# Key selection done once per pair of tiles, with a reordered round for each parity, a double-width k_sel, and mx_ps and m_sel moved

A Trainium2 kernel in raw Bass, reviewed for correctness before it was run.

## The reference

~~~python
import numpy as np
import jax
import jax.numpy as jnp
def _softmax(x, axis=-1):
    return jax.nn.softmax(x, axis=axis)
def _gelu(x):
    return jax.nn.gelu(x, approximate=True)
def _silu(x):
    return jax.nn.silu(x)
def _sigmoid(x):
    return jax.nn.sigmoid(x)
def _layernorm(x, axis=-1, eps=1e-05):
    m = jnp.mean(x, axis=axis, keepdims=True)
    v = jnp.var(x, axis=axis, keepdims=True)
    return (x - m) / jnp.sqrt(v + eps)
def _scatter_add(tgt, idx, src, axis=0):
    return tgt.at[idx].add(src)
def _segment_sum(src, seg, n):
    return jax.ops.segment_sum(src, seg, n)
kernel_name = 'mk_adj_preln_d2_adj_r2_c309c0'
def setup_inputs(seed: int=0):
    np.random.seed(seed)
    _w = jnp.asarray
    def _rec_inputs():
        import jax
        import jax.numpy as jnp
        _gk = jax.random.key(seed)
        x = -0.000929 + 1 * jax.random.normal(jax.random.fold_in(_gk, 1), (8192, 128), jnp.float32)
        _a = jax.random.bernoulli(jax.random.fold_in(_gk, 2), 0.000976562, (8192, 8192))
        adj = _a.astype(jnp.int32)
        return (x, adj)
    x, adj = _rec_inputs()
    def _L0_gnn_setup():
        import jax, jax.numpy as jnp
        import numpy as np
        N = 4096
        IN_F = 128
        N_HID = 64
        OUT_F = 128
        NEG = -9000000000000000.0
        def _xavier(key, shape, gain=1.414):
            fan_in, fan_out = shape
            a = gain * np.sqrt(6.0 / (fan_in + fan_out))
            return jax.random.uniform(key, shape, jnp.float32, -a, a)
        key = jax.random.key(seed)
        k_h, k_adj, k_ws, k_wt, k_wc = jax.random.split(key, 5)
        h = jax.random.normal(k_h, (N, IN_F), dtype=jnp.float32)
        adj = jax.random.randint(k_adj, (N, N), 0, 2, dtype=jnp.int32)
        Ws = _xavier(k_ws, (IN_F, N_HID))
        Wt = _xavier(k_wt, (IN_F, N_HID))
        Wc = _xavier(k_wc, (IN_F, OUT_F))
        return {'h': h, 'adj': adj, 'Ws': Ws, 'Wt': Wt, 'Wc': Wc}
    _L0_gnn_all = _L0_gnn_setup()
    _L0_gnn_in = {k: v for k, v in _L0_gnn_all.items() if k in ('Ws', 'Wt', 'Wc')}
    del _L0_gnn_all
    def _L1_gnn_setup():
        import jax, jax.numpy as jnp
        import numpy as np
        N = 4096
        IN_F = 128
        OUT_F = 128
        ALPHA = 0.2
        NEG_INF = -9000000000000000.0
        key = jax.random.key(seed)
        k1, k2, k3, k4 = jax.random.split(key, 4)
        h = jax.random.normal(k1, (N, IN_F), dtype=jnp.float32)
        adj = jax.random.randint(k2, (N, N), 0, 2, dtype=jnp.int32)
        W = jax.random.normal(k3, (IN_F, OUT_F), dtype=jnp.float32) * (1.0 / np.sqrt(IN_F))
        limit = 1.414 * np.sqrt(6.0 / (2 * OUT_F + 1))
        a = jax.random.uniform(k4, (2 * OUT_F, 1), dtype=jnp.float32, minval=-limit, maxval=limit)
        return {'h': h, 'adj': adj, 'W': W, 'a': a}
    _L1_gnn_all = _L1_gnn_setup()
    _L1_gnn_in = {k: v for k, v in _L1_gnn_all.items() if k in ('W', 'a')}
    del _L1_gnn_all
    return {'x': x, 'adj': adj, 'L0_gnn_Ws': _L0_gnn_in['Ws'], 'L0_gnn_Wt': _L0_gnn_in['Wt'], 'L0_gnn_Wc': _L0_gnn_in['Wc'], 'L1_gnn_W': _L1_gnn_in['W'], 'L1_gnn_a': _L1_gnn_in['a']}
def reference(x, adj, L0_gnn_Ws, L0_gnn_Wt, L0_gnn_Wc, L1_gnn_W, L1_gnn_a):
    import jax
    import jax.numpy as jnp
    def _L0_gnn_ref(h, adj, Ws, Wt, Wc):
        import jax, jax.numpy as jnp
        import numpy as np
        N = 4096
        IN_F = 128
        N_HID = 64
        OUT_F = 128
        NEG = -9000000000000000.0
        def _xavier(key, shape, gain=1.414):
            fan_in, fan_out = shape
            a = gain * np.sqrt(6.0 / (fan_in + fan_out))
            return jax.random.uniform(key, shape, jnp.float32, -a, a)
        Whs = h @ Ws
        Wht = h @ Wt
        e = jnp.einsum('nh,mh->nm', Whs, Wht)
        z = jnp.where(adj > 0, e, jnp.asarray(NEG, e.dtype))
        alpha = jax.nn.softmax(z, axis=-1)
        Whc = h @ Wc
        h_prime = alpha @ Whc
        return h_prime
    def _L1_gnn_ref(h, adj, W, a):
        import jax, jax.numpy as jnp
        import numpy as np
        N = 4096
        IN_F = 128
        OUT_F = 128
        ALPHA = 0.2
        NEG_INF = -9000000000000000.0
        Wh = h @ W
        a1 = a[:OUT_F, 0]
        a2 = a[OUT_F:, 0]
        s1 = Wh @ a1
        s2 = Wh @ a2
        e = jax.nn.leaky_relu(s1[:, None] + s2[None, :], negative_slope=ALPHA)
        masked = jnp.where(adj > 0, e, NEG_INF)
        attention = jax.nn.softmax(masked, axis=1)
        h_prime = attention @ Wh
        return jax.nn.elu(h_prime)
    h = jnp.maximum(_layernorm(x, axis=-1), 0.0)
    x = x + _L0_gnn_ref(h, adj, L0_gnn_Ws, L0_gnn_Wt, L0_gnn_Wc)
    h = jnp.maximum(_layernorm(x, axis=-1), 0.0)
    x = x + _L1_gnn_ref(h, adj, L1_gnn_W, L1_gnn_a)
    return x
_drawn_inputs = setup_inputs
def setup_inputs(seed=0):
    import zlib
    import numpy as np
    out = dict(_drawn_inputs(seed))
    spreads = {}
    factors = {}
    for name, (base, spread) in spreads.items():
        noise = np.random.default_rng([zlib.crc32(name.encode()), seed]).standard_normal(out[name].shape)
        drawn = base * np.exp(spread * noise) if base else spread * noise
        out[name] = jnp.asarray(drawn.astype(out[name].dtype))
    for name, factor in factors.items():
        out[name] = (out[name] * factor).astype(out[name].dtype)
    return out
~~~

## The kernel before

This version passed the check below.

Parts that the change does not touch are left out, as marked.

~~~python
import math
from contextlib import ExitStack
import numpy as np
import concourse.bass as bass
from concourse import mybir
F32 = mybir.dt.float32
F16 = mybir.dt.float16
BF16 = mybir.dt.bfloat16
F8 = mybir.dt.float8e4
I32 = mybir.dt.int32
U32 = mybir.dt.uint32
ALU = mybir.AluOpType
ACT = mybir.ActivationFunctionType
AX_X = mybir.AxisListType.X
P = 128
D = 128
NHID = 64
STEPS = 8
LAG = 10
PRE = 16.0
SCORE = PRE * PRE
OFF = float(2 ** 53)
LOWEST = -3.0e38
FLOOR = -float(2 ** 40)
SLOPE = 0.2
SHIFT = 50.0
UNIT = 2.0 ** -90
NONE = 2.0 ** 84
DEPTH = 30.0
EPS = 1e-5
S2_LIMIT = 4.5
S1_LIMIT = 40.0
W_LIMIT = 4.0
BD = 32.0
VW = D + 1
MASK_LEAD = 2
SLOT = 32
QB = P // SLOT
XW = D + 4
BENT = (6, 7)
TOP_LIMIT = float(2 ** 50)
def gnn_kernel(nc, x, xB, adj, adjB, Ws, Wt, Wc, W1, a1, out, x_mid, sel, sel_pick):
    N = x.shape[0]
    TILES = N // P
    CW = N // STEPS
    MW = 2 * CW
    MCH = N // MW
    GW = 4 * P
    GROUPS = N // GW
    NB = TILES
    SB = NB // QB
    QCH = NB // 4
    assert CW == 2 * GW and TILES == 64 and D == P
    with ExitStack() as ctx:
        def sb(name, shape, dt):
            return ctx.enter_context(nc.sbuf_tensor(name, shape, dt))
        def pb(name, shape, dt):
            return ctx.enter_context(nc.psum_tensor(name, shape, dt))
        def sem(name):
            return ctx.enter_context(nc.semaphore(name))
        arena = sb("arena", [P, 6 * N], F32)
        def part(start, words, dt=F32):
            view = arena[:, start:start + words]
            return view if dt == F32 else view.bitcast(dt)
        ADJ, VALS, KP, QQ, MASK, CC, POSX, VS, PT, K2, MS, END, TOP = (
            0, 8192, 16384, 20480, 28672, 32768, 34816, 36864, 40992, 43040, 44064, 45088, 46080)
        y_rows = part(ADJ, N).rearrange("p (t d) -> p t d", d=D)
        c_vals = part(VALS, 8192, F16).rearrange("p (b v) -> p b v", v=2 * D)
        kp = part(KP, 4096, F16).rearrange("p (b k) -> p b k", k=2 * NHID)
        cq_hi = part(QQ, 4096, F16)
        cq_lo = part(QQ + 4096, 4096, F16)
        MASK_AT = (MASK, MASK + 2048, ADJ + 4096, ADJ + 6144)
        mask_8 = [part(at, 2048, F8).rearrange("p (b n) -> p b n", n=P) for at in MASK_AT]
        mask_u = [part(at, 2048, U32).rearrange("p (b w) -> p b w", w=P // 4) for at in MASK_AT]
        pick = part(CC, 1024, F8).rearrange("p (u b s) -> p u b s", u=2, s=SLOT)
        pick_w = part(CC, 1024, F16).rearrange("p (u n) -> p u n", u=2)
        posx = part(POSX, NB // 2, F16)
        pos_top = part(POSX + NB // 2, NB // 2, F16)
        v_sel = part(VS, 2 * SB * VW).rearrange("p (r s v) -> p r s v", r=2, v=VW)
        p_T = part(PT, 2048)
        k_sel = part(K2, 1024, F16)
        m_sel = part(MS, 1024, F16).rearrange("p (u s w) -> p u s w", u=2, w=P // 2)
        m_sel8 = part(MS, 1024, F8).rearrange("p (r s n) -> p r s n", r=2, n=P)
        assert VS + 2 * SB * VW <= PT and END <= TOP
        ind_raw = part(TOP + 2048, NB)
        row_max = part(TOP + 2048 + NB, NB)
        mx_b = part(TOP + 2304, P)
        mean_rows = [part(at, 65, BF16)[:, 0:VW] for at in (END, TOP + 2560)]
        mean_left = part(END + 65, P)
        no_edge = part(TOP + 2432, 2 * TILES).rearrange("p (k t) -> p k t", k=2)
        tri_f = part(TOP + 2560, P)
        tri = part(TOP + 2688, P // 2, F16)
        off_i = part(TOP + 2752, P // 2, BF16)
        ones_b = part(TOP + 2816, P // 2, BF16)
        slot_i = part(TOP + 2880, SLOT, I32)
        slots = part(TOP + 2912, SLOT // 2, F16)
        ind = part(TOP + 2992, NB // 2, F16)
        wv = part(VALS, NB * XW, F16).rearrange("p (b l v) -> p b l v", l=2, v=XW)
        assert NB * XW <= QQ - VALS
        r_row = part(QQ, N)
        bdv = part(MASK, 2 * 4 * XW).rearrange("p (r i v) -> p r i v", r=2, v=XW)
        ca_rep = part(MASK + 8 * XW, 2 * P).rearrange("p (k n) -> p k n", k=2)
        x1_sel = part(VS, 2 * SB * XW).rearrange("p (r s v) -> p r s v", r=2, v=XW)
        W1A = VS + 2 * SB * XW
        w_raw = [part(at, 2048).rearrange("p (s n) -> p s n", n=P) for at in (W1A, 5120)]
        w_msk = part(W1A + 2048, 4096).rearrange("p (r s n) -> p r s n", r=2, n=P)
        assert W1A + 6144 <= TOP + 2304 and 5120 + 2048 <= VALS
        m_in = part(MASK + 2048, 1024, F16).rearrange("p (r n) -> p r n", r=2)
        m_in8 = part(MASK + 2048, 1024, F8).rearrange("p (r s n) -> p r s n", r=2, n=P)
        tot = part(0, STEPS * VW).rearrange("p (n v) -> p n v", v=VW)
# ... lines 111 to 115 left out
        off_sb = part(3 * N, N // 4, BF16).rearrange("p (b n) -> p b n", b=4)
        vals = part(3 * N + N // 4, N, F16).rearrange("p (t v) -> p t v", v=2 * D)
        QK = 4 * N + N // 4
        qk = part(QK, 3 * N // 2, F16).rearrange("p (k n) -> p k n", k=3)
        q_hi, q_lo, k_hl = qk[:, 0, :], qk[:, 1, :], qk[:, 2, :]
        s_row = part(QK, N)
        p_hi = part(5 * N + 3 * N // 4, N // 8, F16).rearrange("p (r n) -> p r n", r=4)
        p_lo = part(5 * N + 7 * N // 8, N // 8, F16).rearrange("p (r n) -> p r n", r=4)
        ga_rep = part(QK + N, 2 * P).rearrange("p (k n) -> p k n", k=2)
        x_all = [part(at, N).rearrange("p (t d) -> p t d", d=D) for at in (VS, ADJ, N, N)]
        X_LOADS = (1, None, 2, 3)
        h_sb = [part(at, 2 * GW).rearrange("p (b n) -> p b n", b=2) for at in (TOP, TOP, 0, 0)]
        hT_sb = [part(at + 2 * GW, 2 * GW).rearrange("p (b n) -> p b n", b=2) for at in (TOP, TOP, 0, 0)]
        a_reps = [None, ca_rep, None, ga_rep]
        x_midB = x_mid.rearrange("(p t) d -> p t d", p=P)
        SPANS = [((0, 16), (16, 32), (32, 64)), ((0, 48), (48, 64)), ((0, TILES),), ((0, TILES),)]
        BEFORE = [0, 3, 5, 6]
        EARLY = 2
        PREFIX_AT = (11, 15)
# ... lines 135 to 164 left out
        stat = sb("stat", [P, TILES, 6], F32)
        ps = pb("ps", [P, 8, GW], F32)
        sc_ps = ps[:, 0:4, :].rearrange("p (b h) n -> p b (h n)", b=2)
        tr_ps = ps[:, 4:6, :]
        ac_ps = ps[:, 6:8, :]
        aux_ps = sc_ps[:, 0, :]
        chk_ps = ps[:, 7, :]
        vs_ps = [ps[:, 2 * b:2 * b + 2, :].rearrange("p h (i c) -> p (h i) c", c=GW // 2)[:, :, 0:D + 2] for b in range(2)]
        row_ps = [ps[:, 6 + b, :] for b in range(2)]
        v_ps = [ac_ps[:, b, :] for b in range(2)]
        KV = NHID + D
        ctr_ps = [ps[:, b, :] for b in range(2)]
        cq_ps = [ps[:, 2 + b, :] for b in range(2)]
        kv_ps = [ps[:, 4 + 2 * b:6 + 2 * b, :].rearrange("p h (i c) -> p (h i) c", c=GW // 2)[:, :, 0:KV] for b in range(2)]
        s_ps = [ps[:, q, :] for q in range(4)]
        kg_ps = ps[:, 4, :]
        vg_ps = ps[:, 5, :]
        mg_ps = ps[:, 6, :]
        pre_ps = ps[:, 6, 0:NB]
        early_ps = ps[:, 6, KV:KV + NB]
        pv_ps = ps[:, 7, 0:VW]
        mx_ps = ps[:, 7, 256:256 + P]
        xg_ps = [ps[:, b, 0:3 * XW] for b in range(3)]
        xv_ps = [ps[:, 3 + b, 0:VW] for b in range(2)]
        dve_chain = sem("dve_chain")
        settled = sem("settled")
        pe_settled = sem("pe_settled")
        moments = sem("moments")
        w_in = sem("w_in")
        xall_in = [sem(f"xall_in{q}") for q in range(4)]
        ident0 = sem("ident0")
# ... lines 196 to 298 left out
        PREP = TILES // 4
        HALF = STEPS // 2
        BATCHES = [(j, 0, STEPS) for j in range(STEPS - 1)] + [(STEPS - 1, 0, HALF), (STEPS - 1, HALF, STEPS)]
        NGRP = 4
        def wait(eng, s, value):
            if not (isinstance(value, int) and value <= 0):
                eng.wait_ge(s, value)
        def within(t, lo, hi):
            return not isinstance(t, int) or lo <= t < hi
        def tile_sweep(eng, step, fetched=True):
# ... lines 309 to 356 left out
        def _(sp):
# ... lines 358 to 372 left out
            def store_y(t, b):
                sp.wait_ge(y_ready, t + 1)
                sp.dma_start(x_midB[:, bass.ds(t, 1), :].rearrange("p o d -> p (o d)"),
                             y_rows[:, bass.ds(t, 1), :].rearrange("p o d -> p (o d)")).then_inc(y_out[b], 16)
            def store_mask(t, b):
                sp.wait_ge(m_evac, t * 4 + 4)
                sp.dma_start(sel[bass.ds(t, 1), :, :].rearrange("o p n -> p (o n)"),
                             m_sel[:, b, :, :].rearrange("p s w -> p (s w)")).then_inc(m_out[b], 16)
            def store_pick(t, b):
                sp.wait_ge(pick_ready, t + 1)
                sp.dma_start(sel_pick[bass.ds(t, 1), :, :].rearrange("o p n -> p (o n)"), pick_w[:, b, :]
                             ).then_inc(pick_out[b], 16)
# ... lines 385 to 436 left out
            def layer_io(layer):
                base = layer * TILES
                src, dst = (x, x_mid) if layer == 0 else (x_mid, out)
                def row_io(t, b, load_adj=True, load_x=True, store=True):
# ... lines 441 to 450 left out
                    if store:
                        sp.dma_start(dst[bass.ts(t - 3, P), :], y_t[:, 1 - b, :]).then_inc(g_y_out[1 - b], 16)
                row_io(0, 0, load_x=False, store=False)
                row_io(1, 1, store=False)
# ... lines 455 to 474 left out
        def _(pool):
# ... lines 476 to 481 left out
            nc.gpsimd.affine_select(out=tri_f[:, :], in_=tri_f[:, :], compare_op=ALU.is_ge, fill=0.0,
                                    base=0, pattern=[[1, P]], channel_multiplier=-1).then_inc(const_pool, 1)
            nc.gpsimd.iota(slot_i[:, :], pattern=[[1, SLOT]], base=1, channel_multiplier=0).then_inc(const_pool, 1)
            nc.gpsimd.memset(ones_b[:, :], 1.0).then_inc(const_pool, 1)
            nc.gpsimd.memset(bounds[:, :], 0.0).then_inc(const_pool, 1)
            def make_h(G, b, mode):
# ... lines 488 to 493 left out
                else:
                    pool.wait_ge(y_ready, (G + 1) * NGRP)
                wait(pool, hT_ps_ready, mode * PREP + G - 1)
                for i, tile in enumerate(tiles):
# ... lines 498 to 537 left out
        def _(pe):
            pe.wait_ge(ident_ready, 1)
            def transpose_h(G, b, mode):
                base = mode * PREP
                dst = ctr_ps[b] if mode == 0 else tr_ps[:, b, :]
                pe.wait_ge(h_ready, G + base + 1)
                if mode < 2:
                    pe.wait_ge(h_pool, G + base + 1)
                wait(pe, hT_ready, G + base - 1)
                for i in range(NGRP):
                    last = nc.tensor.transpose(dst[:, i * P:(i + 1) * P],
                                               h_sb[mode][:, b, i * P:(i + 1) * P], ident[:, :])
                last.then_inc(hT_ps_ready, 1)
            def prefix(t, dst):
                pe.wait_ge(ind_ready, t + 1)
                if dst is pre_ps:
                    wait(pe, m_evac, t * 4)
                nc.tensor.matmul(dst, tri[:, :], ind[:, :], start=True, stop=True).then_inc(pre_ready, 1)
            def project(G, b, base, mode):
                pe.wait_ge(hT_ready, G + base + 1)
                wait(pe, proj_lo, G + base - 1)
                hT = hT_sb[mode][:, b, :]
                if mode == 0 and G in PREFIX_AT:
                    prefix(PREFIX_AT.index(G), early_ps)
                if mode == 0:
                    nc.tensor.matmul(cq_ps[b], w_sb[:, 0, :], hT, start=True, stop=True)
                    for i in range(NGRP):
# ... lines 565 to 572 left out
                elif mode == 2:
                    nc.tensor.matmul(sc_ps[:, b, 0:GW], w_sb[:, 0, :], hT, start=True, stop=True)
                    nc.tensor.matmul(sc_ps[:, b, GW:2 * GW], w_sb[:, 1, :], hT, start=True, stop=True)
                else:
                    nc.tensor.matmul(sc_ps[:, b, 0:GW], wa_rep[:, 1, :], hT, start=True, stop=True)
                    for i in range(NGRP):
                        nc.tensor.matmul(sc_ps[:, b, GW + i:GW + i + 1], hT[:, i * P:(i + 1) * P],
                                         wa_rep[:, 0, 0:1], start=True, stop=True)
                for i in range(NGRP if mode >= 2 else 0):
# ... lines 582 to 584 left out
            def prepare(mode):
# ... lines 586 to 590 left out
                for b in range(2):
                    if mode == 1 and b == 1:
                        pe.wait_ge(y_ready, TILES)
                    project(b, b, base, mode)
                    transpose_h(b + 2, b, mode)
# ... lines 596 to 600 left out
                project(PREP - 1, 1, base, mode)
            def turn_weights(k, dst):
                pe.wait_ge(w_in, 112 * (k + 1))
                nc.tensor.transpose(dst[:, 0:P], w_sb[:, 0, :], ident[:, :]).then_inc(wT_ps, 1)
            def score_vectors(k, dst):
                pe.wait_ge(wT_ready, k + 1)
                nc.tensor.matmul(dst[:, P:3 * P], w_sb[:, 2, :],
                                 a_reps[2 * k + 1][:, :, :].rearrange("p k n -> p (k n)"),
                                 start=True, stop=True).then_inc(wa_ps, 1)
            def settle():
                pe.sem_inc(pe_settled, 1)
            def pick_keys(t, b, g):
                wait(pe, k_evac, t * 4 + g)
                settle()
                for k in range(SB):
                    last = nc.tensor.matmul(kg_ps[:, k * SLOT:(k + 1) * SLOT], kp[:, g * SB + k, :],
                                            pick[:, b, g * SB + k, :], start=True, stop=True)
                last.then_inc(kg_done, 1)
            def pick_values(t, b, g):
                wait(pe, v_evac, t * 4 + g)
                settle()
                for s in range(4):
                    for l in range(2):
                        for j in range(QB):
                            k = (g * 4 + s) * QB + j
                            last = nc.tensor.matmul(vg_ps[j * SLOT:(j + 1) * SLOT, s * D:(s + 1) * D],
                                                    pick[:, b, k, :], c_vals[:, k, l * D:(l + 1) * D],
                                                    start=(l == 0), stop=(l == 1), skip_group_check=True)
                last.then_inc(vg_done, 1)
            def pick_mask(t, b, q):
                if q == 0:
                    pe.wait_ge(pick_ready, t + 1)
                wait(pe, m_evac, t * 4 + q)
                settle()
                mask = mask_8[t if isinstance(t, int) and t < 4 else b]
                for s in range(4):
                    for j in range(QB):
                        k = (q * 4 + s) * QB + j
                        last = nc.tensor.matmul(mg_ps[j * SLOT:(j + 1) * SLOT, s * P:(s + 1) * P],
                                                pick[:, b, k, :], mask[:, k, :],
                                                start=True, stop=True, skip_group_check=True)
                last.then_inc(mg_done, 1)
            def scores(t, b, q):
                pe.wait_ge(k_evac, t * 4 + (q + 1))
                pe.wait_ge(m_evac, t * 4 + (q + 1))
                wait(pe, p_done, t * 2 + (q // 2 - 1))
                settle()
                dst = s_ps[q]
                nc.tensor.matmul(dst, off_i, m_sel8[:, b, 4 * q:4 * q + 4, :].rearrange("p s n -> p (s n)"),
                                 start=True, stop=False, skip_group_check=True)
                for k in range(4):
                    at = (4 * q + k) * P
                    for n, rows in enumerate((cq_hi, cq_lo)):
                        last = nc.tensor.matmul(dst[:, k * P:(k + 1) * P], k_sel[:, at:at + P],
                                                rows[:, bass.ts(t, P)], start=False, stop=(n == 1),
                                                skip_group_check=True)
                last.then_inc(sc_done, 1)
            def turn_maximum(t):
                pe.wait_ge(mx_ready, t + 1)
                wait(pe, y_ready, t - 1)
                nc.tensor.transpose(mx_ps, mx_b[:, :], ident[:, :]).then_inc(mx_turned, 1)
            def weigh(t, b, g):
                pe.wait_ge(p_done, t * 2 + (g // 2 + 1))
                pe.wait_ge(v_evac, t * 4 + (g + 1))
                if g == 0:
                    wait(pe, y_ready, t)
                    pe.wait_ge(top_done, min(t + 2, TILES) if isinstance(t, int) else t + 2)
                    nc.tensor.matmul(pv_ps, ones_b[:, :], mean_rows[0], start=True, stop=False, skip_group_check=True)
                for k in range(4):
                    s = 4 * g + k
                    last = nc.tensor.matmul(pv_ps, p_T[:, s * P:(s + 1) * P], v_sel[:, b, s, :],
                                            start=False, stop=(s == SB - 1), skip_group_check=True)
                last.then_inc(pv_done, 1)
            def tile_step(i, b):
                e, a, c, d, cb = i - 1, i - 2, i - 3, i - 4, 1 - b
                if isinstance(i, int) and i == 2:
                    pe.wait_ge(mean_ready, 1)
                if isinstance(i, int) and i == 4:
                    pe.wait_ge(rows_ready, 1)
                if isinstance(i, int) and i == TILES + 2:
                    pe.wait_ge(m_evac, TILES * 4)
                    turn_weights(0, mg_ps)
                if isinstance(i, int) and i == TILES + 3:
                    score_vectors(0, mg_ps)
                if there(i, 3):
                    scores(c, cb, 3)
                    pick_values(c, cb, 2)
                if there(i, 2):
                    pick_mask(a, b, 2)
                    pick_keys(a, b, 1)
                if there(i, 3):
                    pick_values(c, cb, 3)
                if there(i, 2):
                    pick_mask(a, b, 3)
                if there(i, 3):
                    turn_maximum(c)
                if there(i, 2):
                    pick_keys(a, b, 2)
                    pick_values(a, b, 0)
                if within(i, EARLY + 1, TILES + 1):
                    prefix(e, pre_ps)
                if there(i, 4):
                    for g in range(4):
                        weigh(d, b, g)
                if there(i, 2):
                    pick_keys(a, b, 3)
                    scores(a, b, 0)
                    pick_values(a, b, 1)
                if there(i, 1):
                    pick_mask(e, cb, 0)
                if there(i, 2):
                    scores(a, b, 1)
                if there(i, 1):
                    pick_keys(e, cb, 0)
                    pick_mask(e, cb, 1)
                if there(i, 2):
                    scores(a, b, 2)
            pe.wait_ge(const_dve, 1)
            prepare(0)
            pe.wait_ge(mean_rep, 1)
            nc.tensor.matmul(aux_ps[:, 0:P], rep[:, 1, :], w_sb[:, 2, :], start=True, stop=True).then_inc(mean_ps, 1)
            pe.wait_ge(proj_lo, PREP)
            tile_sweep(pe, tile_step)
            pe.wait_ge(k_evac, TILES * 4)
            pe.wait_ge(v_evac, TILES * 4)
            pe.wait_ge(wa_ready, 1)
            prepare(1)
            def pick_rows(t, b, g):
                if g == 0:
                    pe.wait_ge(pick_ld[b], (t - b) * 8 + 16)
                wait(pe, xg_evac, t * 6 + (g - 2))
                for s in range(3 * g, min(3 * g + 3, SB)):
                    for l in range(2):
                        for j in range(QB):
                            at = (s - 3 * g) * XW
                            last = nc.tensor.matmul(xg_ps[g % 3][j * SLOT:(j + 1) * SLOT, at:at + XW],
                                                    pick[:, b, s * QB + j, :], wv[:, s * QB + j, l, :],
                                                    start=(l == 0), stop=(l == 1), skip_group_check=True)
                last.then_inc(xg_done, 1)
# ... lines 740 to 751 left out
            def weigh_rows(t, b, h):
# ... lines 753 to 757 left out
                for s in range(8 * h, 8 * h + 8):
                    last = nc.tensor.matmul(xv_ps[b], w_msk[:, b, s, :], x1_sel[:, b, s, 0:VW],
                                            start=False, stop=(s == SB - 1), skip_group_check=True)
                last.then_inc(xv_done, 1)
            def selected_keys():
# ... lines 763 to 838 left out
        def _(act):
# ... lines 840 to 864 left out
            def high_parts(G, b, base, mode):
# ... lines 866 to 868 left out
                if mode == 0:
# ... lines 870 to 872 left out
                    nc.scalar.activation(c_vals[:, tiles, 0:D],
                                         kv_ps[b][:, :, NHID:KV], ACT.Copy).then_inc(proj_hi, 1)
                    return
                if mode == 2:
# ... lines 877 to 880 left out
                nc.scalar.activation(vals[:, tiles, 0:D],
                                     v_ps[b].rearrange("p (i d) -> p i d", d=D), ACT.Copy).then_inc(proj_hi, 1)
            def deviations(mode, k):
                at = slice(*SPANS[mode][k])
                act.wait_ge(var_ready, BEFORE[mode] + k + 1)
                nc.scalar.activation(rstd[:, 0, at], rstd[:, 1, at], ACT.Sqrt).then_inc(std_ready, 1)
            def rows(G, mode):
# ... lines 888 to 892 left out
                else:
                    act.wait_ge(y_ready, (G + 1) * NGRP)
                make_h(G, G % 2, mode)
            def second_preparation():
# ... lines 897 to 947 left out
                    else:
                        high_parts(G, b, base, mode)
                group(0, 0, True)
                group(1, 1, True)
                group_sweep(act, mode, lambda G, b: group(G, b, True))
                group(PREP - 2, 0, False)
                group(PREP - 1, 1, False)
            def take_keys(t, g):
                act.wait_ge(kg_done, t * 4 + (g + 1))
                nc.scalar.activation(k_sel[:, g * GW:(g + 1) * GW], kg_ps, ACT.Copy).then_inc(k_evac, 1)
            def take_values(t, b, g):
                act.wait_ge(vg_done, t * 4 + (g + 1))
                wait(act, pv_done, t * 4 + (g - 7))
                nc.scalar.activation(v_sel[:, b, 4 * g:4 * g + 4, 0:D],
                                     vg_ps.rearrange("p (s v) -> p s v", v=D), ACT.Copy).then_inc(v_evac, 1)
            def take_mask(t, b, q):
                act.wait_ge(mg_done, t * 4 + (q + 1))
                if q == 0:
                    wait(act, m_out[b], (t - b) * 8)
                act.sem_inc(evac_settled, 1)
                nc.scalar.activation(m_sel8[:, b, 4 * q:4 * q + 4, :].rearrange("p s n -> p (s n)"), mg_ps,
                                     ACT.Copy, bias=-1.0, saturate=False).then_inc(m_evac, 1)
            def exps(t, h):
                act.wait_ge(max_done, t + 1)
                wait(act, pv_done, t * 4 + (2 * h - 2))
                nc.scalar.activation(p_T[:, h * 1024:(h + 1) * 1024],
                                     ps[:, 2 * h:2 * h + 2, :].rearrange("p b n -> p (b n)"), ACT.Exp,
                                     bias=neg_max[:, 0:1], scale=1.0 / SCORE).then_inc(p_done, 1)
            def tile_step(i, b):
                e, a, c, cb = i - 1, i - 2, i - 3, 1 - b
                if there(i, 3):
                    take_values(c, cb, 2)
                if there(i, 2):
                    take_mask(a, b, 2)
                    take_keys(a, 1)
                if there(i, 3):
                    take_values(c, cb, 3)
                if there(i, 2):
                    take_mask(a, b, 3)
                    take_keys(a, 2)
                if there(i, 3):
                    exps(c, 0)
                if there(i, 2):
                    take_values(a, b, 0)
                    take_keys(a, 3)
                if there(i, 3):
                    exps(c, 1)
                if there(i, 2):
                    take_values(a, b, 1)
                if there(i, 1):
                    take_mask(e, cb, 0)
                    take_keys(e, 0)
                    take_mask(e, cb, 1)
            first_preparation()
            tile_sweep(act, tile_step)
            second_preparation()
            def take_rows(t, b, g):
                act.wait_ge(xg_done, t * 6 + (g + 1))
                n = min(3, SB - 3 * g)
                nc.scalar.activation(x1_sel[:, b, 3 * g:3 * g + n, :].rearrange("p s v -> p (s v)"),
                                     xg_ps[g % 3][:, 0:n * XW], ACT.Copy).then_inc(xg_evac, 1)
            for g in range(6):
                take_rows(0, 0, g)
# ... lines 1011 to 1026 left out
            def take_sum(t, b, u, batch):
                act.wait_ge(xv_done, t * 2 + 2)
                if u == 0:
                    wait(act, h8_ready, batch)
                nc.scalar.activation(tot[:, u, :], xv_ps[b], ACT.Copy).then_inc(tot_in, 1)
            def exp_h(j):
                at = slice(*BATCHES[j][1:])
                act.wait_ge(h8_ready, j + 1)
                nc.scalar.activation(e8[:, at, :], y8[:, at, :], ACT.Exp).then_inc(h8_exp, 1)
            def selected_keys():
                def step(j, u):
# ... lines 1038 to 1042 left out
                    if u:
                        take_sum(t - 1, 1 - u % 2, u - 1, j)
                    elif not isinstance(j, int) or j:
                        take_sum(t - 1, 1, STEPS - 1, j - 1)
                    if u == 1 and (not isinstance(j, int) or j):
# ... lines 1048 to 1066 left out
            def layer_steps(layer):
                base = layer * TILES
                def step(t, b, c):
# ... lines 1070 to 1073 left out
                    for i in range(2):
                        q = 2 * c + i
                        g = tau * GROUPS + (q - 2 * LAG)
                        if back(t, b, q)[3]:
                            act.wait_ge(tr_ready, g + 1)
                            wait(act, g_pv_done, g - 3)
                            nc.scalar.activation(p_hi[:, q % 4, :], tr_ps[:, i, :], ACT.Copy).then_inc(hi_done, 1)
                        if there and i == 0:
                            if c == 0:
# ... lines 1083 to 1115 left out
        def _(dve):
# ... lines 1117 to 1233 left out
            def indicate(t, b, h):
                for c in (2 * h, 2 * h + 1):
                    if isinstance(t, int) and t < 4:
                        dve.wait_ge((adj_in if t < 2 else adj_early)[b][c], 16)
                    else:
                        dve.wait_ge(adj_in[b][c], (t - b) * 8)
                at = slice(2 * h * QCH, (2 * h + 2) * QCH)
                mask = mask_u[t if isinstance(t, int) and t < 4 else b]
                nc.vector.reduce_max(ind_raw[:, at], mask[:, at, :], AX_X).then_inc(ind_max, 1)
                if h == 1:
                    dve.wait_ge(ind_max, t * 2 + 2)
                    nc.vector.tensor_scalar(ind[:, :], ind_raw, 0.0, None, ALU.is_gt).then_inc(ind_ready, 1)
            def place(t, src):
                dve.wait_ge(pre_ready, t + 1)
                dve.wait_ge(ind_ready, t + 1)
                wait(dve, pos_kept, t)
                nc.vector.tensor_tensor(posx, src, ind, ALU.mult).then_inc(posx_ready, 1)
            def make_pick(t, b):
                dve.wait_ge(posx_ready, t + 1)
                wait(dve, vg_done, t * 4 - 4)
                wait(dve, pick_out[b], (t - b) * 8)
                settle()
                wide = [P, NB, SLOT]
                nc.vector.tensor_tensor(pick[:, b, :, :], posx.unsqueeze(2).to_broadcast(wide),
                                        slots[:, :].unsqueeze(1).to_broadcast(wide), ALU.is_equal, saturate=False
                                        ).then_inc(pick_ready, 1)
                wait(dve, pos_kept, t)
                nc.vector.tensor_tensor(pos_top, pos_top, posx, ALU.max).then_inc(pos_kept, 1)
            def part_maximum(t, h):
                dve.wait_ge(sc_done, t * 4 + (2 * h + 2))
                nc.vector.reduce_max(mx[:, h:h + 1], ps[:, 2 * h:2 * h + 2, :].rearrange("p b n -> p (b n)"), AX_X
                                     ).then_inc(part_max, 1)
            def spread_maximum(t):
                dve.wait_ge(part_max, t * 2 + 2)
                nc.vector.scalar_tensor_tensor(mx_b[:, :], mx[:, 0:1].to_broadcast([P, P]), FLOOR,
                                               mx[:, 1:2].to_broadcast([P, P]), ALU.max, ALU.max
                                               ).then_inc(mx_ready, 1)
            def maximum(t):
                dve.wait_ge(mx_turned, t + 1)
                nc.vector.reduce_max(row_max[:, bass.ds(t, 1)], mx_ps, AX_X).then_inc(top_done, 1)
                dve.wait_ge(top_done, t + 1)
                wait(dve, p_done, t * 2)
                nc.vector.tensor_scalar(neg_max[:, 0:1], row_max[:, bass.ds(t, 1)], -1.0 / SCORE, SHIFT, ALU.mult, ALU.add
# ... lines 1277 to 1281 left out
            def finish(t, b):
# ... lines 1283 to 1285 left out
                nc.vector.scalar_tensor_tensor(own, pv_ps[:, 0:D], invs[:, bass.ds(t, 1)], x_t[:, b, :],
                                               ALU.mult, ALU.add).then_inc(y_ready, 1)
                dve.wait_ge(y_ready, t + 1)
                nc.vector.bn_stats(stat[:, bass.ds(t, 1), :].rearrange("p o f -> p (o f)"), own
                                   ).then_inc(moments, 1)
            def tile_step(i, b):
                e, a, c, d = i - 1, i - 2, i - 3, i - 4
                if isinstance(i, int) and i < EARLY:
                    return
                if there(i, 3):
                    spread_maximum(c)
                if within(i, EARLY + 1, TILES + 1):
                    indicate(e, 1 - b, 1)
                if there(i, 3):
                    maximum(c)
                if isinstance(i, int) and i == 3:
                    mean_parts(mean_rows[0], mean_left, link)
                if within(i, EARLY + 1, TILES + 1):
                    place(e, pre_ps)
                if there(i, 1):
                    make_pick(e, 1 - b)
                if isinstance(i, int) and i == TILES + 2:
                    dve.wait_ge(mg_done, TILES * 4)
                    turn_weights(0, mg_ps)
                    variances(1, 0)
                if isinstance(i, int) and i == TILES + 3:
                    score_vectors(0, mg_ps)
                    scales(1, 0)
                if there(i, 4):
                    denominator(d)
                    finish(d, b)
                if there(i, 2):
                    part_maximum(a, 0)
                if within(i, EARLY, TILES):
                    indicate(i, b, 0)
                if there(i, 2):
                    part_maximum(a, 1)
            def first_preparation():
                all_moments(0, 0)
                variances(0, 0)
                scales(0, 0)
                all_moments(0, 1)
                variances(0, 1)
                half_moments(4)
                scales(0, 1)
                for G in range(PREP):
# ... lines 1332 to 1481 left out
            def below_zero(j):
                at = slice(*BATCHES[j][1:])
                dve.wait_ge(h8_exp, j + 1)
                nc.vector.tensor_scalar(e8[:, at, :], e8[:, at, :], 1.0, -1.0, ALU.min, ALU.add).then_inc(elu_part, 1)
            def finish_b(j):
                at = slice(*BATCHES[j][1:])
# ... lines 1488 to 1519 left out
            def layer_steps(layer):
# ... lines 1521 to 1540 left out
                def row_finish(t, b):
# ... lines 1542 to 1555 left out
                    else:
                        chained(t, off + 2, nc.vector.tensor_scalar(u_t[:, 0, :], lo, inv[:, 1:2], None, ALU.mult))
                        chained(t, off + 3, nc.vector.scalar_tensor_tensor(u_t[:, 1, :], hi, inv[:, 1:2], u_t[:, 0, :],
                                                                           ALU.mult, ALU.add))
                        nc.vector.tensor_scalar(u_t[:, 2, :], u_t[:, 1, :], 0.0, None, ALU.min).then_inc(elu_in, 1)
                def elu(t, b):
                    tau = t + base
# ... lines 1563 to 1644 left out
_INS = ["x", "xB", "adj", "adjB", "L0_gnn_Ws", "L0_gnn_Wt", "L0_gnn_Wc", "L1_gnn_W", "L1_gnn_a"]
# ... lines 1646 to 1648 left out
def kernel(**inputs):
# ... lines 1650 to 1655 left out
    for name in _INS:
# ... lines 1657 to 1664 left out
        args.append(nc.dram_tensor(f"in_{name}", a.shape, _mybir.dt.from_np(a.dtype), kind="ExternalInput").ap())
    shape = inputs["x"].shape
    out = nc.dram_tensor("out_x", shape, _mybir.dt.float32, kind="ExternalOutput").ap()
    x_mid = nc.dram_tensor("x_mid", shape, _mybir.dt.float32, kind="Internal").ap()
    sel = nc.dram_tensor("sel", (shape[0] // P, P, 1024), _mybir.dt.float16, kind="Internal").ap()
    sel_pick = nc.dram_tensor("sel_pick", (shape[0] // P, P, 1024), _mybir.dt.float16, kind="Internal").ap()
# ... lines 1671 to 1674 left out
~~~

## The change

The change gathers selected keys for two neighbouring tiles in one pass. Each `kp` block is loaded as stationary operand once and multiplied by both halves of `pick`, so a pair takes 8 groups of 8 matmuls instead of 8 groups of 16. `k_sel` becomes `[P, 2, 2048]`, and `m_sel` moves into the unused half of the `CC` area to make room. The PE, ACT and DVE rounds are rewritten separately for even and odd steps, and `mx_ps` moves from bank 7 to bank 6 so that `weigh` can be spread among other matmuls.

~~~diff
--- before.py
+++ after.py
@@ -62,9 +62,9 @@
         def part(start, words, dt=F32):
             view = arena[:, start:start + words]
             return view if dt == F32 else view.bitcast(dt)
         ADJ, VALS, KP, QQ, MASK, CC, POSX, VS, PT, K2, MS, END, TOP = (
-            0, 8192, 16384, 20480, 28672, 32768, 34816, 36864, 40992, 43040, 44064, 45088, 46080)
+            0, 8192, 16384, 20480, 28672, 32768, 34816, 36864, 40992, 43040, 33792, 45088, 46080)
         y_rows = part(ADJ, N).rearrange("p (t d) -> p t d", d=D)
         c_vals = part(VALS, 8192, F16).rearrange("p (b v) -> p b v", v=2 * D)
         kp = part(KP, 4096, F16).rearrange("p (b k) -> p b k", k=2 * NHID)
         cq_hi = part(QQ, 4096, F16)
@@ -77,9 +77,9 @@
         posx = part(POSX, NB // 2, F16)
         pos_top = part(POSX + NB // 2, NB // 2, F16)
         v_sel = part(VS, 2 * SB * VW).rearrange("p (r s v) -> p r s v", r=2, v=VW)
         p_T = part(PT, 2048)
-        k_sel = part(K2, 1024, F16)
+        k_sel = part(K2, 2048, F16).rearrange("p (u n) -> p u n", u=2)
         m_sel = part(MS, 1024, F16).rearrange("p (u s w) -> p u s w", u=2, w=P // 2)
         m_sel8 = part(MS, 1024, F8).rearrange("p (r s n) -> p r s n", r=2, n=P)
         assert VS + 2 * SB * VW <= PT and END <= TOP
         ind_raw = part(TOP + 2048, NB)
@@ -176,15 +176,15 @@
         ctr_ps = [ps[:, b, :] for b in range(2)]
         cq_ps = [ps[:, 2 + b, :] for b in range(2)]
         kv_ps = [ps[:, 4 + 2 * b:6 + 2 * b, :].rearrange("p h (i c) -> p (h i) c", c=GW // 2)[:, :, 0:KV] for b in range(2)]
         s_ps = [ps[:, q, :] for q in range(4)]
-        kg_ps = ps[:, 4, :]
+        kg_ps = ps[:, 4, :].rearrange("p (u k s) -> p u k s", u=2, s=SLOT)
         vg_ps = ps[:, 5, :]
         mg_ps = ps[:, 6, :]
         pre_ps = ps[:, 6, 0:NB]
         early_ps = ps[:, 6, KV:KV + NB]
         pv_ps = ps[:, 7, 0:VW]
-        mx_ps = ps[:, 7, 256:256 + P]
+        mx_ps = ps[:, 6, 3 * P:4 * P]
         xg_ps = [ps[:, b, 0:3 * XW] for b in range(3)]
         xv_ps = [ps[:, 3 + b, 0:VW] for b in range(2)]
         dve_chain = sem("dve_chain")
         settled = sem("settled")
@@ -551,8 +551,9 @@
             def prefix(t, dst):
                 pe.wait_ge(ind_ready, t + 1)
                 if dst is pre_ps:
                     wait(pe, m_evac, t * 4)
+                    wait(pe, top_done, t - 1)
                 nc.tensor.matmul(dst, tri[:, :], ind[:, :], start=True, stop=True).then_inc(pre_ready, 1)
             def project(G, b, base, mode):
                 pe.wait_ge(hT_ready, G + base + 1)
                 wait(pe, proj_lo, G + base - 1)
@@ -608,14 +609,16 @@
                                  a_reps[2 * k + 1][:, :, :].rearrange("p k n -> p (k n)"),
                                  start=True, stop=True).then_inc(wa_ps, 1)
             def settle():
                 pe.sem_inc(pe_settled, 1)
-            def pick_keys(t, b, g):
+            def pick_keys(t, g):
+                if g == 0:
+                    pe.wait_ge(pick_ready, t + 2)
                 wait(pe, k_evac, t * 4 + g)
                 settle()
-                for k in range(SB):
-                    last = nc.tensor.matmul(kg_ps[:, k * SLOT:(k + 1) * SLOT], kp[:, g * SB + k, :],
-                                            pick[:, b, g * SB + k, :], start=True, stop=True)
+                for k in range(8):
+                    last = nc.tensor.matmul(kg_ps[:, :, k, :], kp[:, g * 8 + k, :],
+                                            pick[:, :, g * 8 + k, :], start=True, stop=True)
                 last.then_inc(kg_done, 1)
             def pick_values(t, b, g):
                 wait(pe, v_evac, t * 4 + g)
                 settle()
@@ -640,9 +643,9 @@
                                                 pick[:, b, k, :], mask[:, k, :],
                                                 start=True, stop=True, skip_group_check=True)
                 last.then_inc(mg_done, 1)
             def scores(t, b, q):
-                pe.wait_ge(k_evac, t * 4 + (q + 1))
+                pe.wait_ge(k_evac, (t - b) * 4 + (2 * q + 2))
                 pe.wait_ge(m_evac, t * 4 + (q + 1))
                 wait(pe, p_done, t * 2 + (q // 2 - 1))
                 settle()
                 dst = s_ps[q]
@@ -650,30 +653,29 @@
                                  start=True, stop=False, skip_group_check=True)
                 for k in range(4):
                     at = (4 * q + k) * P
                     for n, rows in enumerate((cq_hi, cq_lo)):
-                        last = nc.tensor.matmul(dst[:, k * P:(k + 1) * P], k_sel[:, at:at + P],
+                        last = nc.tensor.matmul(dst[:, k * P:(k + 1) * P], k_sel[:, b, at:at + P],
                                                 rows[:, bass.ts(t, P)], start=False, stop=(n == 1),
                                                 skip_group_check=True)
                 last.then_inc(sc_done, 1)
             def turn_maximum(t):
                 pe.wait_ge(mx_ready, t + 1)
-                wait(pe, y_ready, t - 1)
+                pe.wait_ge(m_evac, min(t + 2, TILES) * 4 if isinstance(t, int) else t * 4 + 8)
                 nc.tensor.transpose(mx_ps, mx_b[:, :], ident[:, :]).then_inc(mx_turned, 1)
             def weigh(t, b, g):
                 pe.wait_ge(p_done, t * 2 + (g // 2 + 1))
                 pe.wait_ge(v_evac, t * 4 + (g + 1))
                 if g == 0:
                     wait(pe, y_ready, t)
-                    pe.wait_ge(top_done, min(t + 2, TILES) if isinstance(t, int) else t + 2)
                     nc.tensor.matmul(pv_ps, ones_b[:, :], mean_rows[0], start=True, stop=False, skip_group_check=True)
                 for k in range(4):
                     s = 4 * g + k
                     last = nc.tensor.matmul(pv_ps, p_T[:, s * P:(s + 1) * P], v_sel[:, b, s, :],
                                             start=False, stop=(s == SB - 1), skip_group_check=True)
                 last.then_inc(pv_done, 1)
             def tile_step(i, b):
-                e, a, c, d, cb = i - 1, i - 2, i - 3, i - 4, 1 - b
+                e, a, c, d = i - 1, i - 2, i - 3, i - 4
                 if isinstance(i, int) and i == 2:
                     pe.wait_ge(mean_ready, 1)
                 if isinstance(i, int) and i == 4:
                     pe.wait_ge(rows_ready, 1)
@@ -681,41 +683,88 @@
                     pe.wait_ge(m_evac, TILES * 4)
                     turn_weights(0, mg_ps)
                 if isinstance(i, int) and i == TILES + 3:
                     score_vectors(0, mg_ps)
+                if b == 0:
+                    even_round(i, e, a, c, d)
+                else:
+                    odd_round(i, e, a, c, d)
+            def even_round(i, e, a, c, d):
                 if there(i, 3):
-                    scores(c, cb, 3)
-                    pick_values(c, cb, 2)
+                    scores(c, 1, 3)
+                    pick_values(c, 1, 2)
                 if there(i, 2):
-                    pick_mask(a, b, 2)
-                    pick_keys(a, b, 1)
+                    pick_mask(a, 0, 2)
                 if there(i, 3):
-                    pick_values(c, cb, 3)
+                    pick_values(c, 1, 3)
                 if there(i, 2):
-                    pick_mask(a, b, 3)
+                    pick_mask(a, 0, 3)
+                    pick_values(a, 0, 0)
+                if there(i, 4):
+                    weigh(d, 0, 0)
                 if there(i, 3):
                     turn_maximum(c)
-                if there(i, 2):
-                    pick_keys(a, b, 2)
-                    pick_values(a, b, 0)
+                if there(i, 4):
+                    weigh(d, 0, 1)
+                    weigh(d, 0, 2)
                 if within(i, EARLY + 1, TILES + 1):
                     prefix(e, pre_ps)
                 if there(i, 4):
-                    for g in range(4):
-                        weigh(d, b, g)
+                    weigh(d, 0, 3)
                 if there(i, 2):
-                    pick_keys(a, b, 3)
-                    scores(a, b, 0)
-                    pick_values(a, b, 1)
+                    pick_values(a, 0, 1)
                 if there(i, 1):
-                    pick_mask(e, cb, 0)
+                    pick_mask(e, 1, 0)
                 if there(i, 2):
-                    scores(a, b, 1)
+                    pick_keys(a, 0)
                 if there(i, 1):
-                    pick_keys(e, cb, 0)
-                    pick_mask(e, cb, 1)
+                    pick_mask(e, 1, 1)
                 if there(i, 2):
-                    scores(a, b, 2)
+                    pick_keys(a, 1)
+                    scores(a, 0, 0)
+            def odd_round(i, e, a, c, d):
+                if there(i, 3):
+                    pick_keys(c, 2)
+                if there(i, 2):
+                    pick_mask(a, 1, 2)
+                if there(i, 3):
+                    pick_keys(c, 3)
+                    scores(c, 0, 1)
+                    pick_values(c, 0, 2)
+                    pick_keys(c, 4)
+                if there(i, 2):
+                    pick_mask(a, 1, 3)
+                if there(i, 3):
+                    pick_keys(c, 5)
+                    scores(c, 0, 2)
+                    pick_values(c, 0, 3)
+                    pick_keys(c, 6)
+                if there(i, 4):
+                    weigh(d, 1, 0)
+                if there(i, 3):
+                    pick_keys(c, 7)
+                    scores(c, 0, 3)
+                if there(i, 2):
+                    pick_values(a, 1, 0)
+                if there(i, 4):
+                    weigh(d, 1, 1)
+                    weigh(d, 1, 2)
+                if there(i, 3):
+                    turn_maximum(c)
+                if there(i, 4):
+                    weigh(d, 1, 3)
+                if within(i, EARLY + 1, TILES + 1):
+                    prefix(e, pre_ps)
+                if there(i, 2):
+                    pick_values(a, 1, 1)
+                    scores(a, 1, 0)
+                    scores(a, 1, 1)
+                if there(i, 1):
+                    pick_mask(e, 0, 0)
+                if there(i, 2):
+                    scores(a, 1, 2)
+                if there(i, 1):
+                    pick_mask(e, 0, 1)
             pe.wait_ge(const_dve, 1)
             prepare(0)
             pe.wait_ge(mean_rep, 1)
             nc.tensor.matmul(aux_ps[:, 0:P], rep[:, 1, :], w_sb[:, 2, :], start=True, stop=True).then_inc(mean_ps, 1)
@@ -953,9 +1002,10 @@
                 group(PREP - 2, 0, False)
                 group(PREP - 1, 1, False)
             def take_keys(t, g):
                 act.wait_ge(kg_done, t * 4 + (g + 1))
-                nc.scalar.activation(k_sel[:, g * GW:(g + 1) * GW], kg_ps, ACT.Copy).then_inc(k_evac, 1)
+                nc.scalar.activation(k_sel[:, :, g * 2 * P:(g + 1) * 2 * P],
+                                     kg_ps.rearrange("p u k s -> p u (k s)"), ACT.Copy).then_inc(k_evac, 1)
             def take_values(t, b, g):
                 act.wait_ge(vg_done, t * 4 + (g + 1))
                 wait(act, pv_done, t * 4 + (g - 7))
                 nc.scalar.activation(v_sel[:, b, 4 * g:4 * g + 4, 0:D],
@@ -973,32 +1023,58 @@
                 nc.scalar.activation(p_T[:, h * 1024:(h + 1) * 1024],
                                      ps[:, 2 * h:2 * h + 2, :].rearrange("p b n -> p (b n)"), ACT.Exp,
                                      bias=neg_max[:, 0:1], scale=1.0 / SCORE).then_inc(p_done, 1)
             def tile_step(i, b):
-                e, a, c, cb = i - 1, i - 2, i - 3, 1 - b
+                e, a, c = i - 1, i - 2, i - 3
+                if b == 0:
+                    if there(i, 3):
+                        take_values(c, 1, 2)
+                    if there(i, 2):
+                        take_mask(a, 0, 2)
+                    if there(i, 3):
+                        take_values(c, 1, 3)
+                    if there(i, 2):
+                        take_mask(a, 0, 3)
+                        take_values(a, 0, 0)
+                    if there(i, 3):
+                        exps(c, 0)
+                        exps(c, 1)
+                    if there(i, 2):
+                        take_values(a, 0, 1)
+                    if there(i, 1):
+                        take_mask(e, 1, 0)
+                    if there(i, 2):
+                        take_keys(a, 0)
+                    if there(i, 1):
+                        take_mask(e, 1, 1)
+                    if there(i, 2):
+                        take_keys(a, 1)
+                    return
                 if there(i, 3):
-                    take_values(c, cb, 2)
+                    take_keys(c, 2)
                 if there(i, 2):
-                    take_mask(a, b, 2)
-                    take_keys(a, 1)
+                    take_mask(a, 1, 2)
                 if there(i, 3):
-                    take_values(c, cb, 3)
+                    take_keys(c, 3)
+                    take_values(c, 0, 2)
+                    take_keys(c, 4)
                 if there(i, 2):
-                    take_mask(a, b, 3)
-                    take_keys(a, 2)
+                    take_mask(a, 1, 3)
+                if there(i, 3):
+                    take_keys(c, 5)
+                    take_values(c, 0, 3)
+                    take_keys(c, 6)
+                    take_keys(c, 7)
+                if there(i, 2):
+                    take_values(a, 1, 0)
                 if there(i, 3):
                     exps(c, 0)
-                if there(i, 2):
-                    take_values(a, b, 0)
-                    take_keys(a, 3)
-                if there(i, 3):
                     exps(c, 1)
                 if there(i, 2):
-                    take_values(a, b, 1)
+                    take_values(a, 1, 1)
                 if there(i, 1):
-                    take_mask(e, cb, 0)
-                    take_keys(e, 0)
-                    take_mask(e, cb, 1)
+                    take_mask(e, 0, 0)
+                    take_mask(e, 0, 1)
             first_preparation()
             tile_sweep(act, tile_step)
             second_preparation()
             def take_rows(t, b, g):
@@ -1250,8 +1326,9 @@
                 nc.vector.tensor_tensor(posx, src, ind, ALU.mult).then_inc(posx_ready, 1)
             def make_pick(t, b):
                 dve.wait_ge(posx_ready, t + 1)
                 wait(dve, vg_done, t * 4 - 4)
+                wait(dve, kg_done, (t - b) * 4)
                 wait(dve, pick_out[b], (t - b) * 8)
                 settle()
                 wide = [P, NB, SLOT]
                 nc.vector.tensor_tensor(pick[:, b, :, :], posx.unsqueeze(2).to_broadcast(wide),
@@ -1291,12 +1368,17 @@
             def tile_step(i, b):
                 e, a, c, d = i - 1, i - 2, i - 3, i - 4
                 if isinstance(i, int) and i < EARLY:
                     return
-                if there(i, 3):
+                if there(i, 3) and b == 0:
+                    part_maximum(c, 1)
                     spread_maximum(c)
                 if within(i, EARLY + 1, TILES + 1):
                     indicate(e, 1 - b, 1)
+                if there(i, 3) and b == 1:
+                    part_maximum(c, 0)
+                    part_maximum(c, 1)
+                    spread_maximum(c)
                 if there(i, 3):
                     maximum(c)
                 if isinstance(i, int) and i == 3:
                     mean_parts(mean_rows[0], mean_left, link)
@@ -1313,14 +1395,12 @@
                     scales(1, 0)
                 if there(i, 4):
                     denominator(d)
                     finish(d, b)
-                if there(i, 2):
+                if there(i, 2) and b == 1:
                     part_maximum(a, 0)
                 if within(i, EARLY, TILES):
                     indicate(i, b, 0)
-                if there(i, 2):
-                    part_maximum(a, 1)
             def first_preparation():
                 all_moments(0, 0)
                 variances(0, 0)
                 scales(0, 0)
~~~

## The check

The check is the build for the chip, then a run in the instruction-level simulator with its race detector on. The run must end, and the outputs must be finite and agree with the reference within bounds. The ways it can end:

A. it passes
B. a data race: two accesses to the same memory (SBUF, PSUM or DRAM) that nothing orders, a PSUM bank conflict among them
C. a semaphore race: a wait that different increments can meet, or an increment or clear that is not ordered with a wait and can change what the wait sees
D. deadlock or hang: instructions wait on each other for ever, whether the build finds the cycle, the simulator stops, or the run times out
E. NaN or inf turns up in an output or on the way
F. wrong values: finite, but they differ from the reference by more than the check allows
G. a read of memory that was never written or still holds another tile's data, or an access out of bounds
H. the build refuses the kernel: no space, an operand or instruction that the hardware rules do not allow, or a check of the builder such as low-precision accumulation
I. the chip stops the program with an error

## The review, before the run

Round i works on tiles e=i-1, a=i-2, c=i-3 and d=i-4, with b = i mod 2.

**Bank 6** deserves the least trust. It now holds `mg_ps`, `pre_ps` and `mx_ps`. The Trainium skill's PSUM page counts any two engines on one bank and quadrant as a collision, reads included.
- ACT mask reads before the transpose: `turn_maximum(c)` waits for `m_evac` (c+2)*4, so all four masks of tile a are evacuated.
- DVE prefix read before the transpose: `pick_mask(a, ., 0)` already waited for `pick_ready` a+1, which follows `place(a)`.
- DVE maximum before the next prefix: `wait(pe, top_done, t - 1)` with t=e gives c+1.
- Next mask write: `pick_mask(e, ., 0)` waits for `pick_ready` e+1. On DVE that follows both `maximum(c)` and `place(e)`.
- Tail: round 65 has no prefix, and `turn_weights` at 66 waits only for `m_evac` and `w_in`. Before it, `scores(63,1,0)` waits for `p_done` 125, which is `exps(62,0)`. That waits for `max_done` 63, so `maximum(62)` has finished.
- At 66 DVE runs `maximum(63)` before its own `turn_weights`. `score_vectors` on PE waits for `wT_ready`. `prepare(1)` waits for `wa_ready`.

**Bank 7.** Only `pv_ps` is left in the sweep. `weigh` g=0 waits for `y_ready` t. No `start=True` reaches this bank between the four groups, so the accumulation survives the interleaving. Dropping the `top_done` wait is sound.

**Bank 4 and k_sel.**
- Each pair makes 8 increments, so its base is t*4 for even t. The final count is 32*8 = 256 = `TILES * 4`, as `prepare(1)` expects.
- `scores` needs 512 columns per q, two groups of 256. Its wait is `(t - b) * 4 + (2 * q + 2)`.
- `take_keys(a,0)` overwrites the previous pair's keys. Their last reader, `scores(c,1,3)`, opens the even round, and `kg_done` comes from later PE work.
- Shapes: out `[P,2,32]`, moving `[P,2,32]`, evacuation `[P,2,256]`. Position (g*8+k)*32+s is the old layout.

**pick.** `pick_keys` g=0 waits for `pick_ready` t+2, so both halves exist. `make_pick` waits for `kg_done` (t-b)*4, all 8 groups of the previous pair, and for `vg_done` t*4-4. The last mask pick of tile t-2 precedes its last value pick on PE.

**Banks 0–3.**
- `scores` waits on `p_done` for the half that it overwrites, and `exps` follows both part maxima.
- For an odd tile, `part_maximum(a,0)` runs after `spread_maximum(c)` has read `mx`. `maximum(c)` has also waited for `mx_turned` by then.
- `spread_maximum` waits for `part_max` 2t+2; those increments still come in tile order.

**Order of counts.** sc runs c:3, a:0 in even rounds and c:1–3, a:0–2 in odd ones. vg and mg run (2,3,0,1). All are sequential, and ACT evacuates in the order in which PE fills each bank.

**Deadlock.**
- Odd round: `scores(c,0,3)` needs `take_keys(c,7)`. The ACT work ahead of that needs only `weigh` of c-2 and earlier PE picks.
- `take_values(a,1,0)` needs `weigh(d,1,0)`, which is earlier on PE.
- Even round: `exps(c,1)` needs `weigh(d,0,3)`, which sits behind `prefix(e)`. The prefix needs only `ind_ready`, `m_evac` and `top_done`.
- Start: DVE runs no part maximum at i=2, and both of tile 0 at i=3. End: on PE, 66 and 67 have only scores, values, `turn_maximum`, weigh, `turn_weights` and `score_vectors` left.

**Memory.**
- `pick` covers 32768–33792, `m_sel` 33792–34816 and POSX starts at 34816.
- `k_sel` covers 43040–45088, ending exactly at END. `p_T` ends at 43040.
- `k_sel` overlaps `x_all[0]`, dead after `prepare(0)`, and `w_msk`, written a phase later.
- The hidden views could use 33792–34816; nothing shown does.

**Numerics.** The products and the score sums are the same as before.

A 0.85, B 0.06, C 0.01, D 0.03, E 0.005, F 0.02, G 0.01, H 0.01, I 0.005.

Forecast: A.

## The result

The version passed the check. It also gave the right result on a Trainium2 chip.

## Which parts matter

Each of these was run through the same check:

- the change without its part at lines 644 to 667 (from `pe.wait_ge(k_evac, t * 4 + (q + 1))`) of the kernel before: was refused by the build ("IndexError: slice (Some(0), Some(128), None) for dimension 1 is out of range [0, 2] for [128, 2, 2048] /   line 310, in tile_sweep: step(i, i % 2) /   line 689, in tile_step: even_round(i, e, a, c, d)")
- the change without its part at lines 957 to 1254 (from `nc.scalar.activation(k_sel[:, g * GW:(g + 1) * GW], kg_ps, ACT.Copy).t`) of the kernel before: was refused by the build ("IndexError: slice (Some(0), Some(512), None) for dimension 1 is out of range [0, 2] for [128, 2, 2048] /   line 1051, in _: tile_sweep(act, tile_step) /   line 310, in tile_sweep: step(i, i % 2)")

## Why

The change passed, and each hazard followed below is closed by a wait or by the order of an engine's own instructions.

**Bank 6** carries the most risk, since it now serves `mg_ps`, `pre_ps` and `mx_ps`. The Trainium skill's PSUM page says that two engines on one bank and quadrant collide even at different columns, so each handover needs an order.
- ACT's last mask read before the transpose: `turn_maximum` waits for `m_evac` at (t+2)*4, all four masks of tile a. In the even round nothing else gives this. `pick_values(a, 0, 0)` waits only for `take_values(c, 1, 3)`, which ACT runs before `take_mask(a, 0, 3)`. Without the wait, PE would overwrite columns 384–511 of `mg_ps` while ACT may still be reading them (not run).
- The limit `min(t + 2, TILES)` matters too. For t = 63 the wait is 256, the final count; 260 would never arrive (not run).
- DVE's read of `mx_ps` before the next prefix: `wait(pe, top_done, t - 1)` with t = e asks for c+1. The `weigh` calls between `turn_maximum` and `prefix` wait for nothing that `maximum(c)` produces. Without this line PE would write columns 0–63 while DVE may be reading 384–511 of the same bank (not run).
- The next mask write waits for `pick_ready` e+1, and DVE makes that pick after `maximum(c)` and `place(e)`.

**Bank 7.** `weigh` now has other PE work between its four groups. `turn_maximum(c)` stands inside that span in both rounds. Had `mx_ps` stayed in bank 7, `weigh` would have written the bank while DVE may still be reading the maximum, because the `top_done` wait is gone (not run). Moving `mx_ps` makes dropping that wait sound.

**Keys.** One pair makes 8 increments, so the base t*4 for even t and the total of 32*8 = 256 = `TILES * 4` agree. Score group q needs 512 columns, two groups of 256, and `(t - b) * 4 + (2 * q + 2)` counts them. The old `t * 4 + (q + 1)` would ask for only q+1 groups for an even tile's scores, half of what they need (not run). `pick_keys` at g = 0 waits for `pick_ready` t+2, since it reads both halves of `pick`. Its matmuls share bank 4, but each is a complete group with `start=True, stop=True`.

**Reuse.** `scores(c, 1, 3)` opens the even round, before the `pick_keys(a, 0)` whose result replaces the old pair's keys. A mask half is rewritten only after `pick_mask(e, ...)`. PE issues that after the scores of tile e-2 that read the half, and `m_out` covers the store.

**What the runs settle.** Both runs with a part left out stopped at build with an `IndexError` on `[128, 2, 2048]`. They show that `scores` and `take_keys` must adopt the new `k_sel` shape together. They never reached the simulator, so they say nothing about any wait. The new `kg_done` wait in `make_pick` may be redundant: PE issues `prefix(e)` after the last key group concerned, and `make_pick` already depends on `pre_ready`. The printed `vals` view runs from 26624 to 34816 and so covers the new place of `m_sel`; the printed write to it, in `high_parts`, comes after the `mode == 0` return. When that write happens relative to the sweep, and what views in the lines left out use those words, is not shown.

## On a chip

A simulator pass leaves open whether bank 6 stays free of collisions under real timing; the Trainium skill's PSUM page says that the hardware does not arbitrate but raises an error and may return wrong data. The chip run gave the right result, which fits the waits in the code, though one result does not cover every timing or every input.

## The review in hindsight

The forecast was right. The deciding step was the treatment of bank 6 as one resource for three views. The review found a line for each handover and counted the tail: `p_done` 125 is `exps(62,0)`, so `maximum(62)` is over before `turn_weights` writes the bank at round 66. The key counts and the even-round dependence of `exps(c,1)` on `weigh(d,0,3)` were also worked out and hold.

One statement about memory was wrong and two places were thinner. The review said that nothing shown uses 33792–34816, but the printed `vals` view starts at 3*N + N//4 = 26624, takes 8192 words and ends at 34816. The memory list names `x_all[0]` and `w_msk` as the views under `k_sel`, but `w_raw[0]` runs from 41088 to 43136 and shares 96 words with it from 43040. That overlap was already in the kernel before, and belongs to the later phase. The printed `qk` (34816 to 47104) and `ga_rep` (43008 to 43264) share words with `k_sel` as well. The review also gave addresses for the moved `m_sel` without saying what protects its halves on reuse; the PE order of `scores` before `pick_mask` does, with `m_out` for the store. The check passed with all three.

The review called the `m_evac` wait in `turn_maximum` sufficient but did not say that the even round has no other protection.

## What to carry to other kernels

When a PSUM view moves into another bank, list every reader and writer of that whole bank, with all their columns, and find the wait for each change of engine; do the last trips separately, where some users drop out. When one gather begins to serve two tiles, recount each wait on its semaphore in the new units, and check that the buffer it reads is complete for both tiles and is not refilled early. A run with a part left out that fails on a shape shows that the shapes belong together, not that the waits in that part are needed.
